# A change to a kernel

A Trainium2 kernel in raw Bass. Each change is traced through the code before it is run; then its result is given, and at the end why.

## The inputs

From the reference program:

~~~python
kernel_name = 'mk_lm_tower_d1_tok_ids1024_r4_3a3f6a'
~~~

The reference program's inputs, by name, type and shape:

~~~text
x: int32 [4, 512]
L0_tok_W: float32 [50257, 256]
L0_attn_Wq: float32 [256, 256]
L0_attn_bq: float32 [256]
L0_attn_Wk: float32 [256, 256]
L0_attn_bk: float32 [256]
L0_attn_Wv: float32 [256, 256]
L0_attn_bv: float32 [256]
L0_attn_Wo: float32 [256, 256]
L0_attn_bo: float32 [256]
L0_ffn_W_qkv: float32 [256, 768]
L0_ffn_b_qkv: float32 [768]
L0_ffn_W_gate: float32 [256, 8]
L0_ffn_b_gate: float32 [8]
L0_ffn_W_experts: float32 [8, 256, 256]
L0_ffn_b_experts: float32 [8, 256]
~~~

## The kernel

This version passes the check below. Parts that the changes do not touch are left out, as marked.

~~~python
from contextlib import ExitStack
import numpy as np
import concourse.bass as bass
from concourse import mybir
F32 = mybir.dt.float32
BF16 = mybir.dt.bfloat16
I32 = mybir.dt.int32
U32 = mybir.dt.uint32
ALU = mybir.AluOpType
ACT = mybir.ActivationFunctionType
AX = mybir.AxisListType
P = 128
B = 4
T = 512
NT = T // P
D = 256
NC = D // P
H = 16
HD = D // H
G = 4
GH = H // G
E = 8
TOP_K = 2
PARTS = 3
# ... lines 25 to 28 left out
KROWS = SHIFT_ROW + 2
VW = 32
VSTRIDE = 20
VCOLS = (H - 1) * VSTRIDE + VW
UNITS = G * NT
# ... lines 34 to 37 left out
LOCAL, FULL = 0, 1
# ... lines 39 to 46 left out
STAGES = ((LOCAL, 0), (LOCAL, 1), (LOCAL, 2), (FULL, 0), (LOCAL, 3), (FULL, 1), (FULL, 2), (FULL, 3))
LAST = len(STAGES) - 1
STAGE = {kb: s for s, kb in enumerate(STAGES)}
# ... lines 50 to 62 left out
HALF_SLOTS = 2 * UNITS
X_STEP = (6, 7)
Q_STEPS = {"first": (9, 10, 11, 12), "second": (10, 11, 14, 16), "later": (9, 11, 13, 15)}
V_STEPS = {"first": (13, 14), "second": (19, 21), LOCAL: (10, 12), FULL: (8, 8, 9, 10)}
# ... lines 67 to 72 stand in the diff
SPARSE = 2
PAIR_TILES = SPARSE * NT
EXPERT_TILES = 2 * PAIR_TILES + E
TILE_JOBS = EXPERT_TILES // 2
# ... lines 77 to 84 left out
def at(b, per_batch, k):
    return b * per_batch + k
# ... lines 87 to 91 left out
V_BEFORE = summed_before([len(V_STEPS[kind]) for kind in (LOCAL, FULL)])
# ... lines 93 to 103 left out
    kind = STAGES[s][0]
# ... lines 105 to 109 left out
    after = STAGES[s + 1][0]
    first, end = (-(-TILES[after] * LEAD[after] * (head - H + j) // LEAD[kind]) for j in (0, 1))
    return [(s + 1, k) for k in range(first, end)]
def gate_step_no(b, k):
    return GATE_STEPS * min(b, SPARSE) + DENSE_GATE_STEPS * max(b - SPARSE, 0) + k
# ... lines 115 to 139 left out
    kind = STAGES[s][0]
# ... lines 141 to 145 left out
def q_step(p):
    return Q_STEPS[("first", "second")[p] if p < 2 else "later"]
def v_step(p):
    return V_STEPS[("first", "second")[p] if p < 2 else STAGES[p][0]]
def prep_jobs(what, b, step):
    jobs = []
    if what in ("local", "full"):
# ... lines 153 to 165 left out
    if what == "experts":
        jobs += [(name, b, i) for name, first in (("xs", 0), ("ex", 2)) for i in range(TILE_JOBS)
                 if step == first + 2 * i]
    if what == "dense":
        jobs += [("dx", b, i) for i in range(DENSE_JOBS) if step == 2 * i]
    return jobs
def half_slot_jobs(s, t):
# ... lines 173 to 178 stand in the diff
        if t % 2 == 1 and output_turned(s, t // 2) is not None:
            jobs.append(("o", output_turned(s, t // 2), 0))
    for what, b, first in PREPS[s]:
        jobs += prep_jobs(what, b, t - first)
    return [job for job in jobs if job[0] not in READ_LATER] + [job for job in jobs if job[0] in READ_LATER]
def all_jobs():
    jobs = []
# ... lines 186 to 188 left out
JOBS = all_jobs()
JOB = {job: n for n, job in enumerate(JOBS)}
def tower(nc, x, tok_w, wq, bq, wk, bk, wv, bv, wo, bo, wqkv, bqkv, wg, bg, wexp, bexp, out):
    with ExitStack() as ctx:
        def sb(name, shape, dt=F32):
            return ctx.enter_context(nc.sbuf_tensor(name, shape, dt))
        def sem(name):
            return ctx.enter_context(nc.semaphore(name))
# ... lines 197 to 200 left out
        xT_local = sb("xT_local", [P, NC, T])
        xT_full = [sb(f"xT_full{k}", [P, NC, T]) for k in (0, 1)]
        AOT = xT_local
        w_q = sb("w_q", [P, NC, D])
        w_k = sb("w_k", [P, NC, D])
        w_v = sb("w_v", [P, NC, D])
        w_o = sb("w_o", [P, NC, D])
# ... lines 208 to 220 stand in the diff
        rest = sb("rest", [P, 2, T])
        QS = [sb(f"QS{k}", [P, H, T], BF16) for k in (0, 1)]
        KS = [sb(f"KS{k}", [P, H, T], BF16) for k in (0, 1)]
        VS = [sb(f"VS{k}", [P, NT, VCOLS]) for k in range(3)]
        prob = sb("prob", [P, 2, GH, T])
        prob_local = prob[:, :, :, :].rearrange("p s i (a w) -> p s a i w", a=2)
        OT = sb("OT", [P, T])
        AO = sb("AO", [P, NT, D])
# ... lines 229 to 236 left out
        ident_bf = sb("ident_bf", [P, P], BF16)
# ... lines 238 to 247 left out
        logit = sb("logit", [P, NT, E])
        neg_top = sb("neg_top", [P, NT])
        gexp = sb("gexp", [P, NT, E])
        gden = sb("gden", [P, NT])
# ... lines 252 to 261 stand in the diff
        comb = [sb(f"comb{k}", [P, NT, E]) for k in (0, 1)]
        sel = sb("sel", [P, PAIR_TILES, E], BF16)
        pick = sb("pick", [P, PAIR_TILES, TOP_K, E])
        picked = sb("picked", [P, PAIR_TILES, TOP_K, E])
        weight = sb("weight", [P, PAIR_TILES, TOP_K])
# ... lines 267 to 275 left out
        earlier = sb("earlier", [P, E, E])
# ... lines 277 to 285 left out
        SC = [ctx.enter_context(nc.psum_tensor(f"SC{i}", [P, T], F32)) for i in (0, 1)]
        ST = [ctx.enter_context(nc.psum_tensor(f"ST{i}", [P, T], F32)) for i in range(3)]
        OB = ctx.enter_context(nc.psum_tensor("OB", [P, T], F32))
# ... lines 289 to 294 left out
        s_w = sem("qkv_weights_loaded")
        s_w2 = sem("other_weights_loaded")
        s_const = sem("constants_set")
        s_zero = sem("zeros_set")
        s_ones = sem("ones_set")
# ... lines 300 to 304 left out
        s_xn = sem("xn")
# ... lines 306 to 312 left out
        s_v_ps = sem("v_in_psum")
        s_v = sem("v")
# ... lines 315 to 327 left out
        s_pv = sem("unit_times_v")
        s_OT = sem("OT")
# ... lines 330 to 335 stand in the diff
        s_wo_ps = sem("projected")
        s_h2 = sem("h2")
        s_gs = sem("gate_steps")
        s_gexp = sem("gate_exp")
        s_comb = sem("comb")
        s_comb_parts = sem("comb_parts")
        s_bias_parts = sem("expert_bias_parts")
        s_bias_stack = sem("expert_bias_stacked")
        s_comb_ps = sem("comb_turned")
        s_combT = sem("combT")
# ... lines 346 to 356 left out
        s_xsT = sem("xsT")
# ... lines 358 to 363 left out
        s_dense = sem("dense_output_added")
# ... lines 365 to 371 stand in the diff
        block = ctx.enter_context(nc.Block())
        def bank_of(job):
            return R[JOB[job] % 2]
        def xT_of(p):
            kind, b = STAGES[p]
            return xT_local if kind == LOCAL else xT_full[b % 2]
# ... lines 378 to 387 left out
        def stack(queue, p, m, third, of_k, written, groups=(0, 2)):
# ... lines 389 to 393 left out
            heads = slice(8 * m + GH * groups[0], 8 * m + GH * groups[1])
            part = scratch[p][2 * m + of_k][:, :, n, :].rearrange("r a n t -> r a (n t)")
            first, second = (product[of_k] for product in PRODUCTS[third])
            src = part[:, first:second + 1:second - first] if first < second else \
                part[:, first:first + 1].to_broadcast([HD, 2, part.shape[-1]])
            queue.dma_start((QS, KS)[of_k][p % 2][third:SHIFT_ROW:THIRDS, heads, :].rearrange("r n t -> r (n t)"), src)\
                .then_inc(s_stacked[p % 2][m] if p > 0 else s_first[2 * m + groups[0]], 16)
        @block.sync
        def _(sp):
            sp.dma_start(ids[:, :], x).then_inc(s_ids, 16)
            for dst, src in ((w_q, wq), (w_k, wk), (w_v, wv)):
                sp.dma_start(dst[:, :, :], src.rearrange("(c p) n -> p c n", p=P)).then_inc(s_w, 16)
# ... lines 406 to 425 stand in the diff
                        sp.wait_ge(s_part, at(p, 4, i + 1))
# ... lines 427 to 461 left out
                            load_weights(b, e)
# ... lines 463 to 469 stand in the diff
                if i == 0:
# ... lines 471 to 474 left out
                sp.dma_start(xs[i % X_RING][:, :, :],
# ... lines 476 to 530 left out
        def _(pool):
# ... lines 532 to 545 left out
            pool.wait_ge(s_zero, 6)
# ... lines 547 to 554 left out
            def expert_constants():
                pool.iota(tile_int[:, :], [[1, EXPERT_TILES]], base=0, channel_multiplier=0).then_inc(s_iota, 1)
# ... lines 557 to 562 stand in the diff
                pool.wait_ge(s_no, 3)
                pool.tensor_scalar(tile_slot[:, :], tile_no[:, :], float(P), None, ALU.mult).then_inc(s_no, 1)
                pool.affine_select(out=tri[:, :], in_=ones_bf[:, :], compare_op=ALU.is_gt, fill=0.0, base=0,
                                   pattern=[[1, P]], channel_multiplier=-1).then_inc(s_no, 1)
            def sort_rows(n):
# ... lines 568 to 571 left out
                pool.indirect_dma_start(
                    x_sorted, bass.IndirectOffsetOnAxis(ap=slots[:, b * NT + t, k:k + 1].bitcast(U32), axis=0),
                    xn_of(STAGE[FULL, b])[:, t, :], None).then_inc(s_sorted[b], 16)
# ... lines 575 to 598 left out
            def inv_std(p):
                pool.wait_ge(s_mv, at(p, 2, 2))
                pool.tensor_tensor(var_eps[:, :], var[:, :], eps[:, :], ALU.add).then_inc(s_eps, 1)
                pool.wait_ge(s_eps, p + 1)
                pool.tensor_tensor(rstd[:, :], var_eps[:, :], minus_half[:, :], ALU.pow).then_inc(s_rstd, 1)
            def third_part(p, i):
# ... lines 605 to 615 stand in the diff
                pool.affine_select(out=own, in_=own, compare_op=ALU.is_ge, fill=0.0, base=0,
                                   pattern=[[0, GH], [1, P]], channel_multiplier=-1).then_inc(s_masked, 1)
            def split_biases():
                pool.wait_ge(s_w2, 16 * OTHER_LOADS)
                pool.tensor_copy(bias_parts[:, 0, :], exp_bias).then_inc(s_bias_parts, 1)
# ... lines 621 to 624 left out
                pool.tensor_copy(bias_parts[:, 1, :], bias_rest).then_inc(s_bias_parts, 1)
# ... lines 626 to 645 left out
            def add_attention(b, g):
                pool.wait_ge(s_norm, G * STAGE[FULL, b] + g + 1)
# ... lines 648 to 652 left out
                pool.tensor_tensor(rows, rows, AF[:, :, columns], ALU.add).then_inc(s_yadd, 1)
            def prep(what, b, step):
                if what in ("local", "full"):
                    p = STAGE[(LOCAL, FULL)[what == "full"], b]
                    if step == (3 if p == 1 else 1):
                        inv_std(p)
# ... lines 659 to 666 stand in the diff
                    for n in range(PAIR_TILES * TOP_K):
                        if step == SCATTER_STEP + n:
# ... lines 669 to 677 left out
            for t in range(START_SLOTS):
# ... lines 679 to 686 left out
                if t == 16:
                    pool.wait_ge(s_w, 16 * QK_LOADS)
            for s in range(len(STAGES)):
                kind, b = STAGES[s]
                for u in range(UNITS):
                    if kind == LOCAL:
# ... lines 693 to 698 stand in the diff
                        if s >= STAGE[LOCAL, B - 1]:
# ... lines 700 to 703 left out
                    if group is not None and group < G * LAST and STAGES[group // G][0] == FULL:
# ... lines 705 to 708 left out
        def _(act):
            def first_part(p, i):
                kind = STAGES[p][0]
                act.wait_ge(s_qk_ps, at(p, 4, i + 1))
                if p > 0:
                    act.wait_ge(s_written[i // 2], 32 * PARTS * p)
                act.activation(parts[:, i, 0, :], bank_of(("q", p, i))[:, :], ACT.Identity,
                               bias=qk_bias[kind][:, i % 2, i // 2:i // 2 + 1]).then_inc(s_part1, 1)
            def second_part(p, i):
                act.wait_ge(s_rest, at(p, 4, i + 1))
                act.copy(parts[:, i, 1, :], rest[:, i % 2, :]).then_inc(s_part2, 1)
            def copy_x(p, c):
                kind, b = STAGES[p]
                act.wait_ge(s_x_ps, at(p, NC, c + 1))
                if kind == FULL and b > 1:
                    act.wait_ge(s_qk_ps, at(STAGE[FULL, b - 2], 4, 4))
                    act.wait_ge(s_v_ps, V_BEFORE[STAGE[FULL, b - 2] + 1])
                if kind == LOCAL and b == 3:
                    act.wait_ge(s_wo_ps, at(1, 2, 2))
# ... lines 728 to 733 stand in the diff
                    act.wait_ge(s_qk_ps, at(STAGE[LOCAL, b // 2 + 2], 4, 4))
                else:
                    act.wait_ge(s_wo_ps, at(b, 2, 0))
                act.copy(AOT[:, c, :], bank_of(("ao", b, c))[:, :]).then_inc(s_ao, 1)
            def copy_sorted(i):
# ... lines 739 to 741 left out
                act.copy(xsT[i % 2][:, :], bank_of(("xs", 0, i))[:, :]).then_inc(s_xsT, 1)
            def copy_shift(group):
# ... lines 744 to 746 left out
                turned = bank_of(("shift", group, 0))[:, :].bitcast(BF16)
                act.copy(shiftT[:, :], turned[0:2 * GH * NT, 0:P]).then_inc(s_shT, 1)
# ... lines 749 to 753 left out
            def exps(s, u, e):
# ... lines 755 to 757 left out
                if e == 0:
                    of_local = kind == LOCAL and not (u < 2 and s > 0 and STAGES[s - 1][0] == FULL)
                    behind = 4 if of_local else 2
                    if unit >= behind:
                        act.wait_ge(s_pv, unit - behind + 1)
                act.wait_ge(s_st_ps, n + 1)
                src = ST[n % 3]
                if kind == FULL:
                    act.activation(prob[:, u % 2, e, :], src[:, :], ACT.Exp, scale=SCALE).then_inc(s_prob, 1)
                else:
                    w = 2 * P if u % NT < NT - 1 else P
                    act.activation(prob_local[:, u % 2, u // 2 % 2, 2 * e:2 * e + 2, 0:w],
                                   src[:, :].rearrange("p (i w) -> p i w", i=2)[:, :, 0:w],
                                   ACT.Exp, scale=SCALE).then_inc(s_prob, 1)
            def prep(what, b, step):
                if what in ("local", "full"):
                    p = STAGE[(LOCAL, FULL)[what == "full"], b]
                    for c in range(NC):
                        if step == X_STEP[c]:
                            copy_x(p, c)
                    if what == "full" and step == GATE_STEP + 1:
                        act.wait_ge(s_gs, gate_step_no(b, 6))
                        act.activation(gexp[:, :, :], logit[:, :, :], ACT.Exp).then_inc(s_gexp, 1)
                    for i in range(4):
                        if step == q_step(p)[i] + (1 if p == 0 else 2):
                            second_part(p, i)
                    for i in range(4):
                        if step == q_step(p)[i]:
                            first_part(p, i)
                    if what == "full" and step == COMB_STEP:
                        act.wait_ge(s_comb_ps, b + 1)
# ... lines 789 to 795 stand in the diff
                            copy_AO(b, c)
# ... lines 797 to 800 left out
            act.wait_ge(s_zero, 2)
            act.activation(first_exp[:, :], eps[:, :], ACT.Exp)
            act.wait_ge(s_w, 16 * QK_LOADS)
# ... lines 804 to 837 left out
        def _(dve):
# ... lines 839 to 858 left out
            def norm_apply(p, t):
# ... lines 860 to 864 left out
                dve.tensor_scalar(xn_of(p)[:, t, :], h[:, b * NT + t, :], mean[:, t:t + 1], rstd[:, t:t + 1],
                                  ALU.subtract, ALU.mult).then_inc(s_xn, 1)
            def leave_rest(p, i):
# ... lines 868 to 871 left out
                dve.scalar_tensor_tensor(out=rest[:, i % 2, :], in0=bank_of(("q", p, i))[:, :],
# ... lines 873 to 891 stand in the diff
                head, i = k // n, k % n
                r = ROWS_BEFORE[s] + k
                own_max, bank = neg_max[s % 2], SC[r % 2]
                dve.wait_ge(s_sc_ps, r + 1)
                if kind == FULL:
                    dve.tensor_reduce(own_max[:, i, head:head + 1], bank[:, :], AX.X, ALU.max,
                                      negate=True).then_inc(s_max, 1)
                elif i == 0:
                    for w in (0, 1):
                        first, last = window_columns(w)
                        dve.tensor_reduce(own_max[:, w, head:head + 1], bank[:, first:last], AX.X, ALU.max,
                                          negate=True).then_inc(s_max, 1)
# ... lines 904 to 924 left out
            def normalise(group):
# ... lines 926 to 931 left out
                dve.reciprocal(rden[:, :, :], o[:, :, :, HD]).then_inc(s_rden, 1)
                dve.wait_ge(s_rden, group + 1)
                attention_before(s, g)
                dst = (AO, AF)[kind][:, :, g * GH * HD:(g + 1) * GH * HD]
# ... lines 936 to 938 left out
            def add_projected(b, j):
                dve.wait_ge(s_hb, at(b, NT, NT))
                dve.wait_ge(s_wo_ps, at(b, 2, j + 1))
                rows = h[:, b * NT + 2 * j:b * NT + 2 * j + 2, :]
                dve.tensor_tensor(rows, bank_of(("wo", b, j))[:, :].rearrange("p (t n) -> p t n", t=2), rows,
                                  ALU.add).then_inc(s_h2, 1)
            def gate_step(b, ins, k):
                ins.then_inc(s_gs, 1)
                dve.wait_ge(s_gs, gate_step_no(b, k))
            def gate_logits(b):
                dve.wait_ge(s_gs, gate_step_no(b, NT))
                gate_step(b, dve.tensor_reduce(neg_top[:, :], logit[:, :, :], AX.X, ALU.max, negate=True), 5)
                gate_step(b, dve.tensor_tensor(logit[:, :, :], logit[:, :, :],
                                               neg_top[:, :].unsqueeze(2).to_broadcast([P, NT, E]), ALU.add), 6)
            def gate_weights(b, quarter):
                by_e = gexp[:, :, :].unsqueeze(3).to_broadcast([P, NT, E, E])
                by_j = gexp[:, :, :].unsqueeze(2).to_broadcast([P, NT, E, E])
                if quarter == 0:
                    dve.wait_ge(s_gexp, b + 1)
                    gate_step(b, dve.tensor_reduce(gden[:, :], gexp[:, :, :], AX.X, ALU.add), 7)
                    dve.reciprocal(grec[:, :], gden[:, :])
                    dve.tensor_tensor(above[:, :, :, :], by_j, by_e, ALU.is_gt)
                if quarter == 1:
                    gate_step(b, dve.tensor_tensor(equal[:, :, :, :], by_j, by_e, ALU.is_equal), 8)
                    gate_step(b, dve.tensor_tensor(equal[:, :, :, :], equal[:, :, :, :],
                                                   before[:, :, :].unsqueeze(1).to_broadcast([P, NT, E, E]),
                                                   ALU.mult), 9)
                if quarter == 2:
                    gate_step(b, dve.tensor_tensor(above[:, :, :, :], above[:, :, :, :], equal[:, :, :, :],
                                                   ALU.add), 10)
                    gate_step(b, dve.tensor_reduce(rank[:, :, :], above[:, :, :, :], AX.X, ALU.add), 11)
                if quarter == 3:
                    gate_step(b, dve.scalar_tensor_tensor(out=chosen[:, :, :], in0=rank[:, :, :],
                                                          scalar=TOP_K - 0.5, in1=gexp[:, :, :], op0=ALU.is_lt,
                                                          op1=ALU.mult), 12)
                    dve.tensor_tensor(comb[b % 2][:, :, :], chosen[:, :, :],
                                      grec[:, :].unsqueeze(2).to_broadcast([P, NT, E]), ALU.mult).then_inc(s_comb, 1)
                if quarter == 4 and b < SPARSE:
                    tiles = slice(b * NT, (b + 1) * NT)
                    dve.wait_ge(s_comb, b + 1)
                    dve.tensor_scalar(sel[:, tiles, :], rank[:, :, :], TOP_K - 0.5, None, ALU.is_lt).then_inc(s_sel, 1)
                    for k in range(TOP_K):
                        gate_step(b, dve.tensor_scalar(pick[:, tiles, k, :], rank[:, :, :], float(k), None,
                                                       ALU.is_equal), 13 + k)
                    gate_step(b, dve.tensor_tensor(picked[:, tiles, :, :], pick[:, tiles, :, :],
                                                   comb[b % 2][:, :, :].unsqueeze(2).to_broadcast([P, NT, TOP_K, E]),
                                                   ALU.mult), 15)
                    gate_step(b, dve.tensor_reduce(weight[:, tiles, :], picked[:, tiles, :, :], AX.X, ALU.add), 16)
            def route_step(ins, k):
                ins.then_inc(s_route, 1)
                dve.wait_ge(s_route, k)
            def expert_blocks():
                dve.wait_ge(s_route_ps, 1)
                dve.wait_ge(s_no, 5)
                cols = bank_of(("route", 0, 0))[:, 0:(PAIR_TILES + 1) * E].rearrange("p (t e) -> p t e", e=E)
                route_step(dve.tensor_tensor(
                    over[:, :, :], cols[:, PAIR_TILES, :].unsqueeze(2).to_broadcast([P, E, BLOCKS]),
# ... lines 996 to 1044 left out
            def add_outputs(b, t):
# ... lines 1046 to 1050 left out
                for k in range(TOP_K):
                    if k > 0:
                        dve.wait_ge(s_moe, 2 * n + k)
                    dve.scalar_tensor_tensor(out=rows, in0=y[n % len(y)][:, k, :],
                                             scalar=weight[:, n, k:k + 1], in1=rows,
                                             op0=ALU.mult, op1=ALU.add).then_inc(s_moe, 1)
            def prep(what, b, step):
                if what in ("local", "full"):
                    p = STAGE[(LOCAL, FULL)[what == "full"], b]
# ... lines 1060 to 1062 left out
                    if step == 1:
                        mean_var(p)
                    if step in (3, 4):
# ... lines 1066 to 1073 stand in the diff
                        if what == "full" and step == GATE_STEP + 3 + 2 * quarter:
                            gate_weights(b, quarter)
# ... lines 1076 to 1088 left out
            def half_slot(s, t, rows):
                for name, of, i in half_slot_jobs(s, t - 1):
                    if name == "q":
# ... lines 1092 to 1097 stand in the diff
                        keep_outputs(i)
                    if name == "dx":
                        add_expert(of, i)
# ... lines 1101 to 1106 left out
            def set_ones(k):
                dve.memset(KS[k][SHIFT_ROW:KROWS, :, :].bitcast(F32), TWO_ONES).then_inc(s_ones, 1)
            for k in range(2):
                set_ones(k)
            for t in range(START_SLOTS):
                half_slot(START, t, first_rows(t))
                if t == VS_ONES:
                    for v in VS:
# ... lines 1115 to 1120 stand in the diff
                    quarters = [rows[i * len(rows) // 4:(i + 1) * len(rows) // 4] for i in range(4)]
                    for step in quarters[0]:
# ... lines 1123 to 1132 left out
            dve.tensor_tensor(rows, rows, AF[:, :, columns], ALU.add).then_inc(s_yadd, 1)
        @block.tensor
        def _(pe):
            def claim(job):
                n = JOB[job]
                if n >= 2:
                    name, of, i = JOBS[n - 2]
                    if name == "shift":
# ... lines 1141 to 1146 stand in the diff
                        pe.wait_ge(s_rest, at(of, 4, i + 1))
                    if name == "v":
                        pe.wait_ge(s_v, V_BEFORE[of] + i + 1)
                        if STAGES[of][0] == FULL:
                            pe.wait_ge(s_gs, gate_step_no(STAGES[of][1], i + 1))
                    if name == "ao":
                        pe.wait_ge(s_ao, at(of, NC, i + 1))
                    if name == "wo":
                        pe.wait_ge(s_h2, at(of, 2, i + 1))
                    if name == "comb":
                        pe.wait_ge(s_combT, of + 1)
                    if name == "eb":
                        pe.wait_ge(s_yb, at(of, 2, i + 1))
                    if name == "route":
                        pe.wait_ge(s_route, 5)
                    if name == "xs":
                        pe.wait_ge(s_xsT, i + 1)
                    if name == "ex":
                        pe.wait_ge(s_ys, i + 1)
                    if name == "dx":
                        pe.wait_ge(s_dense, at(of - SPARSE, NT * E, 2 * (i + 1)))
                return bank_of(job)
# ... lines 1169 to 1171 left out
            def turn_x(p, c):
                bank = claim(("x", p, c))
                for t in range(NT):
                    pe.wait_ge(s_xn, at(p, NT, t + 1))
                    mm = pe.transpose(bank[:, t * P:(t + 1) * P], xn_of(p)[:, t, c * P:(c + 1) * P], ident[:, :])
                mm.then_inc(s_x_ps, 1)
            def project_qk(p, i, between):
# ... lines 1179 to 1182 left out
                for c in range(NC):
# ... lines 1184 to 1187 left out
                    mm = pe.matmul(bank[:, :], w, xT_of(p)[:, c, :], start=(c == 0), stop=(c == NC - 1))
                mm.then_inc(s_qk_ps, 1)
            def project_v(p, j, between):
                kind = STAGES[p][0]
                bank = claim(("v", p, j))
                if kind == FULL:
                    pe.wait_ge(s_xT, at(p, NC, NC))
                for t in (j,) if kind == FULL else (2 * j, 2 * j + 1):
                    if t == 2 * j + 1:
                        between()
                    for c in range(NC):
                        w = w_v[:, c, :] if kind == LOCAL else w_qkv[:, c, 2 * D:3 * D + E]
                        first = t % 2 * D if kind == LOCAL else 0
                        mm = pe.matmul(bank[:, first:first + w.shape[-1]], xT_of(p)[:, c, t * P:(t + 1) * P], w,
                                       start=(c == 0), stop=(c == NC - 1))
                mm.then_inc(s_v_ps, 1)
# ... lines 1204 to 1222 stand in the diff
                for t in range(NT):
                    mm = pe.transpose(bank[:, t * P:(t + 1) * P], AO[:, t, c * P:(c + 1) * P], ident[:, :])
                mm.then_inc(s_ao_ps, 1)
            def project_out(b, j, between):
                bank = claim(("wo", b, j))
                pe.wait_ge(s_ao, at(b, NC, NC))
                for t in (2 * j, 2 * j + 1):
                    if t == 2 * j + 1:
                        between()
                    for c in range(NC):
                        mm = pe.matmul(bank[:, (t % 2) * D:(t % 2 + 1) * D], AOT[:, c, t * P:(t + 1) * P], w_o[:, c, :],
                                       start=(c == 0), stop=(c == NC - 1))
                mm.then_inc(s_wo_ps, 1)
            def count_rows():
                bank = claim(("route", 0, 0))
# ... lines 1238 to 1242 left out
                for t in range(PAIR_TILES):
                    mm = pe.matmul(cols[:, t + 1:, :], ones_bf[:, :],
# ... lines 1245 to 1269 left out
            def dense_expert(b, i, between):
# ... lines 1271 to 1274 left out
                for t in (first, first + 1):
                    if t == first + 1:
                        between()
                    for c in range(NC):
                        mm = pe.matmul(bank[:, t % 2 * D:(t % 2 + 1) * D], xT_full[b % 2][:, c, t * P:(t + 1) * P],
                                       w_exp[n % W_RING][:, c, :], start=(c == 0), stop=(c == NC - 1))
                mm.then_inc(s_ex_ps, 1)
            def turn_shift(group):
                turned = claim(("shift", group, 0))[:, :].bitcast(BF16)
# ... lines 1284 to 1286 left out
            def turn_O(group):
                bank = claim(("o", group, 0))
                pe.wait_ge(s_OT, group + 1)
                for t in range(NT):
                    mm = pe.transpose(bank[:, t * P:(t + 1) * P], OT[:, t * P:(t + 1) * P], ident[:, :])
                mm.then_inc(s_OT_ps, 1)
            def half_slot(s, t, rows):
# ... lines 1294 to 1297 left out
                for n, (name, of, i) in enumerate(half_slot_jobs(s, t)):
                    if n == 2:
                        between()
                    if name == "shift":
# ... lines 1302 to 1307 stand in the diff
                        project_qk(of, i, between)
                    if name == "v":
                        project_v(of, i, between)
                    if name == "ao":
                        turn_AO(of, i)
# ... lines 1313 to 1426 left out
def kernel(**inputs):
# ... lines 1428 to 1431 left out
    for name in _INS:
# ... lines 1433 to 1437 left out
        args.append(nc.dram_tensor(f"in_{name}", a.shape, mybir.dt.from_np(a.dtype), kind="ExternalInput").ap())
# ... lines 1439 to 1442 left out
~~~

## The check

Each version is built for the chip and then run in the instruction-level simulator with its race detector on. The run must end, and the outputs must be finite and agree with the reference within bounds. A version can fail by a data race, a semaphore race, a deadlock, NaN or inf, wrong values, a read of memory that it has not written, or a refusal by the build. The simulator fills memory that was never written with NaN and refuses most reads of bytes that still belong to an earlier tile.

## Change 1, to the kernel above

~~~diff
--- before.py
+++ after.py
@@ -67,6 +67,9 @@
 GATE_STEP, COMB_STEP, EB_STEP = 10, 22, (25, 27)
 SPLIT_STEP = 20
 BIAS_PRODUCTS = ((0, 0), (0, 1), (0, 2), (1, 0), (1, 1), (2, 0))
+BIAS_ROWS = E + 1
+STACK_ROWS = len(BIAS_PRODUCTS) * E + PARTS
+BO_SLOT = 5
 AO_STEP, WO_STEP = (2, 6), (8, 9)
 GATE_STEPS, DENSE_GATE_STEPS = 16, 12
 READ_LATER = ("q", "ex", "dx", "o", "eb", "route")
@@ -173,6 +176,8 @@
     if s > START and t < 0:
         s, t = s - 1, (START_SLOTS if s == 0 else HALF_SLOTS) + t
     jobs = [("shift", 0, 0)] if s == START and t == START_SHIFT else []
+    if (s, t) == (0, 1):
+        jobs.append(("bo", 0, 0))
     if s > START:
         if t % 2 == shift_half(s, t // 2) and shift_turned(s, t // 2) is not None:
             jobs.append(("shift", shift_turned(s, t // 2), 0))
@@ -208,13 +213,14 @@
         w_qkv = sb("w_qkv", [P, NC, 3 * D + E])
         w_exp = [w_q, w_k, w_v] + [sb(f"w_exp{k}", [P, NC, D]) for k in range(W_RING - 3)]
         xs = [sb(f"xs{k}", [P, 2, D]) for k in range(X_RING)]
-        exp_bias, bias_rest = (xs[k][0:E, 0, :] for k in (1, 2))
-        bias_parts = xs[0][0:E, :, :].bitcast(BF16).rearrange("e j n -> e (j n)")[:, 0:PARTS * D]\
+        exp_bias, bias_rest = (xs[k][0:BIAS_ROWS, 0, :] for k in (1, 2))
+        bias_parts = xs[0][0:BIAS_ROWS, :, :].bitcast(BF16).rearrange("e j n -> e (j n)")[:, 0:PARTS * D]\
             .rearrange("e (a n) -> e a n", a=PARTS)
         xsT = [sb(f"xsT{k}", [P, 2 * NC * P]) for k in (0, 1)]
         ys = [sb(f"ys{k}", [P, 2, D]) for k in range(Y_RING)]
         qk_bias = [sb(f"qk_bias{k}", [P, 2, NC]) for k in (0, 1)]
-        v_bias = [sb(f"v_bias{k}", [P, D]) for k in (0, 1)]
+        bv_cols = sb("bv_cols", [P, NC])
+        bv_wide = xsT[1][:, 0:NC * P].rearrange("p (c m) -> p c m", c=NC)
         o_bias = sb("o_bias", [P, D])
         gate_bias = sb("gate_bias", [P, E])
         parts = sb("parts", [P, 4, PARTS, T], BF16)
@@ -252,10 +258,12 @@
         grec = sb("grec", [P, NT])
         above = sb("above", [P, NT, E, E])
         equal = sb("equal", [P, NT, E, E])
-        comb_parts = sb("comb_parts", [P, NT, len(BIAS_PRODUCTS), E], BF16)
+        comb_stack = sb("comb_stack", [P, NT, STACK_ROWS], BF16)
+        comb_ones = comb_stack[:, :, STACK_ROWS - PARTS:STACK_ROWS]
+        comb_parts = comb_stack[:, :, 0:STACK_ROWS - PARTS].rearrange("p t (n e) -> p t n e", e=E)
         comb_rest = sb("comb_rest", [P, NT, E])
-        combT = sb("combT", [len(BIAS_PRODUCTS) * E, T], BF16)
-        bias_stack = sb("bias_stack", [len(BIAS_PRODUCTS) * E, D], BF16)
+        combT = sb("combT", [STACK_ROWS, T], BF16)
+        bias_stack = sb("bias_stack", [STACK_ROWS, D], BF16)
         before = sb("before", [P, E, E])
         rank = sb("rank", [P, NT, E])
         chosen = sb("chosen", [P, NT, E])
@@ -330,6 +338,9 @@
         s_OT_ps = sem("OT_turned")
         s_rden = sem("reciprocals")
         s_norm = sem("group_normalised")
+        s_bv = sem("bv_widened")
+        s_bo_ps = sem("bv_projected")
+        s_bo = sem("bo_complete")
         s_hb = sem("bo_added")
         s_ao_ps = sem("AO_turned")
         s_ao = sem("AOT")
@@ -365,7 +376,7 @@
         s_w_dense = [sem(f"dense_weights{k}") for k in range(W_RING)]
         s_yadd = sem("attention_added")
         s_out = sem("output_written")
-        QK_LOADS, OTHER_LOADS = 9, 10
+        QK_LOADS, OTHER_LOADS = 8, 12
         STACK_PIECES = 2 * THIRDS
         STACK_LOADS = 16 * STACK_PIECES
         STACK_SLOT = 2
@@ -406,20 +417,20 @@
             for j, src in enumerate((bq, bk)):
                 for c in range(NC):
                     sp.dma_start(qk_bias[LOCAL][:, j, c:c + 1], src[c * P:(c + 1) * P].unsqueeze(1)).then_inc(s_w, 16)
-            for dst, src in ((v_bias[LOCAL], bv), (o_bias, bo)):
-                sp.dma_start(dst[:, :], src.rearrange("(a n) -> a n", a=1).to_broadcast([P, D])).then_inc(s_w, 16)
+            sp.dma_start(o_bias[:, :], bo.rearrange("(a n) -> a n", a=1).to_broadcast([P, D])).then_inc(s_w, 16)
             sp.wait_ge(s_rows[0], 16 * NT)
             sp.dma_start(w_o[:, :, :], wo.rearrange("(c p) n -> p c n", p=P)).then_inc(s_w2, 16)
+            for c in range(NC):
+                sp.dma_start(bv_cols[:, c:c + 1], bv[c * P:(c + 1) * P].unsqueeze(1)).then_inc(s_w2, 16)
             sp.dma_start(w_qkv[:, :, 0:3 * D], wqkv.rearrange("(c p) n -> p c n", p=P)).then_inc(s_w2, 16)
             sp.dma_start(w_qkv[:, :, 3 * D:3 * D + E], wg.rearrange("(c p) n -> p c n", p=P)).then_inc(s_w2, 16)
             for j in range(2):
                 for c in range(NC):
                     sp.dma_start(qk_bias[FULL][:, j, c:c + 1], bqkv[j * D + c * P:j * D + (c + 1) * P].unsqueeze(1))\
                         .then_inc(s_w2, 16)
-            sp.dma_start(v_bias[FULL][:, :], bqkv[2 * D:3 * D].rearrange("(a n) -> a n", a=1).to_broadcast([P, D]))\
-                .then_inc(s_w2, 16)
             sp.dma_start(gate_bias[:, :], bg.rearrange("(a n) -> a n", a=1).to_broadcast([P, E])).then_inc(s_w2, 16)
-            sp.dma_start(exp_bias, bexp).then_inc(s_w2, 16)
+            sp.dma_start(exp_bias[0:E, :], bexp).then_inc(s_w2, 16)
+            sp.dma_start(exp_bias[E:BIAS_ROWS, :], bqkv[2 * D:3 * D].rearrange("(a n) -> a n", a=1)).then_inc(s_w2, 16)
             def write_parts(p, m):
                 for i in (2 * m, 2 * m + 1):
                     for a, s_part in enumerate((s_part1, s_part2, s_part3)):
@@ -463,7 +474,10 @@
             def stack_biases():
                 sp.wait_ge(s_bias_parts, 4)
                 for n, (_, a) in enumerate(BIAS_PRODUCTS):
-                    sp.dma_start(bias_stack[n * E:(n + 1) * E, :], bias_parts[:, a, :]).then_inc(s_bias_stack, 16)
+                    sp.dma_start(bias_stack[n * E:(n + 1) * E, :], bias_parts[0:E, a, :]).then_inc(s_bias_stack, 16)
+                for a in range(PARTS):
+                    n = STACK_ROWS - PARTS + a
+                    sp.dma_start(bias_stack[n:n + 1, :], bias_parts[E:BIAS_ROWS, a, :]).then_inc(s_bias_stack, 16)
             def zero_sorted(j):
                 sp.dma_start(x_sorted[j * P:(j + 1) * P, :], ys[0][:, 0, :]).then_inc(s_filled, 16)
             def load_sorted(i):
@@ -557,6 +571,7 @@
                 pool.iota(row_int[:, :], [[0, 1]], base=0, channel_multiplier=1).then_inc(s_iota, 1)
                 pool.memset(ys[0][:, 0, :], 0.0).then_inc(s_iota, 1)
                 pool.memset(ones_bf[:, :], 1.0).then_inc(s_no, 1)
+                pool.memset(comb_ones, 1.0).then_inc(s_zero, 1)
                 pool.wait_ge(s_iota, 3)
                 pool.tensor_copy(tile_no[:, :], tile_int[:, :]).then_inc(s_no, 1)
                 pool.tensor_copy(row_no[:, :], row_int[:, :]).then_inc(s_no, 1)
@@ -605,11 +620,12 @@
                 pool.wait_ge(s_part2, at(p, 4, i + 1))
                 pool.tensor_tensor(parts[:, i, 2, :], rest[:, i % 2, :], parts[:, i, 1, :],
                                    ALU.subtract).then_inc(s_part3, 1)
-            def add_bo(b):
-                pool.wait_ge(s_xn, at(STAGE[LOCAL, b], NT, NT))
-                for t in range(NT):
-                    pool.tensor_tensor(h[:, b * NT + t, :], h[:, b * NT + t, :], o_bias[:, :], ALU.add)\
-                        .then_inc(s_hb, 1)
+            def add_bo(n):
+                if n == 0:
+                    pool.wait_ge(s_bo, 1)
+                if n % NT == 0:
+                    pool.wait_ge(s_xn, at(STAGE[LOCAL, n // NT], NT, NT))
+                pool.tensor_tensor(h[:, n, :], h[:, n, :], o_bias[:, :], ALU.add).then_inc(s_hb, 1)
             def mask(s, u):
                 pool.wait_ge(s_prob, SCORES_BEFORE[s] + BANKS[LOCAL] * (u + 1))
                 own = prob_local[:, u % 2, u // 2 % 2, :, 0:P]
@@ -659,8 +675,9 @@
                     for i in range(4):
                         if step == q_step(p)[i] + 3:
                             third_part(p, i)
-                    if what == "local" and step == (24 if p == 0 else q_step(p)[3] + 4):
-                        add_bo(b)
+                    if what == "local" and p > 1 and step == q_step(p)[3] + 4:
+                        for t in range(NT):
+                            add_bo(b * NT + t)
                     if what == "full" and step == SPLIT_STEP:
                         split_comb(b)
                 if what == "route":
@@ -693,6 +710,8 @@
                         mask(s, u)
                     if (s, u) == (0, 4):
                         gather(3)
+                    if s == 0 and BO_SLOT <= u < BO_SLOT + 2 * NT:
+                        add_bo(u - BO_SLOT)
                     if (s, u) == (0, 12):
                         split_biases()
                     for t in (2 * u, 2 * u + 1):
@@ -728,6 +747,17 @@
                 elif kind == LOCAL and b > 0:
                     act.wait_ge(s_qk_ps, at(p, 4, 0))
                 act.copy(xT_of(p)[:, c, :], bank_of(("x", p, c))[:, :]).then_inc(s_xT, 1)
+            def store_v(p, j):
+                kind = STAGES[p][0]
+                act.wait_ge(s_v_ps, V_BEFORE[p] + j + 1)
+                if p == 0:
+                    act.wait_ge(s_ones, 5)
+                if p >= 3:
+                    act.wait_ge(s_pv, UNITS * (p - 2))
+                bank, tiles = bank_of(("v", p, j)), 1 if kind == FULL else 2
+                heads = VS[p % 3][:, tiles * j:tiles * (j + 1), 0:H * VSTRIDE].rearrange("p t (n v) -> p t n v", n=H)
+                act.copy(heads[:, :, :, 0:HD],
+                         bank[:, 0:tiles * D].rearrange("p (t n d) -> p t n d", t=tiles, n=H)).then_inc(s_v, 1)
             def copy_AO(b, c):
                 act.wait_ge(s_ao_ps, at(b, NC, c + 1))
                 if b in (0, 2):
@@ -789,7 +819,10 @@
                         if b > 0:
                             act.wait_ge(s_eb_ps, at(b, 2, 0))
                         turned = bank_of(("comb", b, 0))[:, :].bitcast(BF16)
-                        act.copy(combT[:, :], turned[0:len(BIAS_PRODUCTS) * E, 0:T]).then_inc(s_combT, 1)
+                        act.copy(combT[:, :], turned[0:STACK_ROWS, 0:T]).then_inc(s_combT, 1)
+                    for j, first in enumerate(v_step(p)):
+                        if step == first:
+                            store_v(p, j)
                 if what == "out":
                     for c in range(NC):
                         if step == AO_STEP[c]:
@@ -873,19 +906,14 @@
                                          scalar=qk_bias[kind][:, i % 2, i // 2:i // 2 + 1],
                                          in1=parts[:, i, 0, :], op0=ALU.add, op1=ALU.subtract)\
                     .then_inc(s_rest, 1)
-            def store_v(p, j):
-                kind = STAGES[p][0]
+            def store_logits(p, j):
                 dve.wait_ge(s_v_ps, V_BEFORE[p] + j + 1)
-                if p >= 3:
-                    dve.wait_ge(s_pv, UNITS * (p - 2))
-                bank, tiles = bank_of(("v", p, j)), 1 if kind == FULL else 2
-                heads = VS[p % 3][:, tiles * j:tiles * (j + 1), 0:H * VSTRIDE].rearrange("p t (n v) -> p t n v", n=H)
-                dve.tensor_tensor(heads[:, :, :, 0:HD],
-                                  bank[:, 0:tiles * D].rearrange("p (t n d) -> p t n d", t=tiles, n=H),
-                                  v_bias[kind][:, :].rearrange("p (o n d) -> p o n d", o=1, n=H)
-                                  .to_broadcast([P, tiles, H, HD]), ALU.add).then_inc(s_v, 1)
-                if kind == FULL:
-                    dve.tensor_tensor(logit[:, j, :], bank[:, D:D + E], gate_bias[:, :], ALU.add).then_inc(s_gs, 1)
+                dve.tensor_tensor(logit[:, j, :], bank_of(("v", p, j))[:, D:D + E], gate_bias[:, :], ALU.add)\
+                    .then_inc(s_gs, 1)
+            def complete_bo():
+                dve.wait_ge(s_w, 16 * QK_LOADS)
+                dve.wait_ge(s_bo_ps, 1)
+                dve.tensor_tensor(o_bias[:, :], bank_of(("bo", 0, 0))[:, 0:D], o_bias[:, :], ALU.add).then_inc(s_bo, 1)
             def maxima(s, k):
                 kind = STAGES[s][0]
                 n = TILES[kind]
@@ -1066,8 +1094,8 @@
                         norm_apply(p, 2 * (step - 3))
                         norm_apply(p, 2 * (step - 3) + 1)
                     for j, first in enumerate(v_step(p)):
-                        if step == first:
-                            store_v(p, j)
+                        if what == "full" and step == first:
+                            store_logits(p, j)
                     if what == "full" and step == GATE_STEP:
                         gate_logits(b)
                     for quarter in range(5):
@@ -1092,6 +1120,8 @@
                         leave_rest(of, i)
                     if name == "o":
                         normalise(of)
+                    if name == "bo":
+                        complete_bo()
                     if name == "eb":
                         add_biases(of, i)
                     if name == "ex":
@@ -1115,6 +1145,7 @@
                         dve.memset(v[:, :, :], 1.0).then_inc(s_ones, 1)
                     dve.wait_ge(s_ones, 5)
             dve.wait_ge(s_w2, 16 * OTHER_LOADS)
+            dve.tensor_copy(bv_wide, bv_cols[:, :].unsqueeze(2).to_broadcast([P, NC, P])).then_inc(s_bv, 1)
             for s in range(len(STAGES)):
                 for u in range(UNITS):
                     rows = rows_beside(s, u)
@@ -1141,6 +1172,8 @@
                         pe.wait_ge(s_shT, of + 1)
                     if name == "o":
                         pe.wait_ge(s_norm, of + 1)
+                    if name == "bo":
+                        pe.wait_ge(s_bo, 1)
                     if name == "x":
                         pe.wait_ge(s_xT, at(of, NC, i + 1))
                     if name == "q":
@@ -1204,19 +1237,26 @@
             def turn_comb(b):
                 turned = claim(("comb", b, 0))[:, :].bitcast(BF16)
                 pe.wait_ge(s_comb_parts, at(b, 4, 4))
+                if b == 0:
+                    pe.wait_ge(s_zero, 7)
                 for t in range(NT):
-                    mm = pe.transpose(turned[0:len(BIAS_PRODUCTS) * E, t * P:(t + 1) * P],
-                                      comb_parts[:, t, :, :].rearrange("p n e -> p (n e)"), ident_bf[:, :])
+                    mm = pe.transpose(turned[0:STACK_ROWS, t * P:(t + 1) * P], comb_stack[:, t, :], ident_bf[:, :])
                 mm.then_inc(s_comb_ps, 1)
             def expert_bias(b, j):
                 bank = claim(("eb", b, j))
                 pe.wait_ge(s_combT, b + 1)
                 if b == 0:
-                    pe.wait_ge(s_bias_stack, 16 * len(BIAS_PRODUCTS))
+                    pe.wait_ge(s_bias_stack, 16 * (len(BIAS_PRODUCTS) + PARTS))
                 for t in (2 * j, 2 * j + 1):
                     mm = pe.matmul(bank[:, (t % 2) * D:(t % 2 + 1) * D], combT[:, t * P:(t + 1) * P], bias_stack[:, :],
                                    start=True, stop=True)
                 mm.then_inc(s_eb_ps, 1)
+            def project_bv():
+                bank = claim(("bo", 0, 0))
+                pe.wait_ge(s_bv, 1)
+                for c in range(NC):
+                    mm = pe.matmul(bank[:, 0:D], bv_wide[:, c, :], w_o[:, c, :], start=(c == 0), stop=(c == NC - 1))
+                mm.then_inc(s_bo_ps, 1)
             def turn_AO(b, c):
                 bank = claim(("ao", b, c))
                 pe.wait_ge(s_norm, G * STAGE[LOCAL, b] + 2 * (c + 1))
@@ -1302,6 +1342,8 @@
                         turn_shift(of)
                     if name == "o":
                         turn_O(of)
+                    if name == "bo":
+                        project_bv()
                     if name == "x":
                         turn_x(of, i)
                     if name == "q":
~~~

### Trace

1. The diff in order, without judgement.
 - Constants: `BIAS_ROWS` = 9, `STACK_ROWS` = 6·8+3 = 51, `BO_SLOT` = 5.
 - A job `("bo", 0, 0)` at stage 0, half slot 1.
 - `exp_bias`, `bias_rest` and `bias_parts` grow to 9 rows. `v_bias` goes; `bv_cols` and `bv_wide` (in `xsT[1]`) come.
 - `comb_stack` [P,4,51] replaces `comb_parts`, which becomes a view; `combT` and `bias_stack` get 51 rows.
 - Semaphores `s_bv`, `s_bo_ps`, `s_bo`; load counts 8 and 12.
 - SP loads `bv_cols` and puts the full V bias in row 8; three more stack DMAs.
 - Pool sets `comb_ones`; `add_bo` is split by tile.
 - ACT takes `store_v`; DVE keeps `store_logits`, gains `complete_bo` and the widening copy.
 - PE gains `project_bv`, a claim case, and 51-row turning.

2. Do the load counts agree? `s_w` has 3 weights, 4 `qk_bias` pieces and `o_bias`: 8, so 128. `s_w2` has `w_o` 1, `bv_cols` 2, `w_qkv` 1, `wg` 1, `qk_bias` 4, `gate_bias` 1, experts 1, row 8 1: 12, so 192. Both match.

3. Is dropping the V bias exact? Local attention divides by the sum of the same probabilities through the ones column, so a bias on V adds `bv` to each normalised row. The projection then adds `bv @ wo`. `project_bv` has `bv_wide[k,c,m] = bv[c*128+k]`, two K=128 matmuls with start on c=0 and stop on c=1, giving the same 256-column row on all 128 partitions. `complete_bo` adds it to `o_bias` once. For full attention, `AF` is added straight into output rows, so its bias may join the expert bias sum; rows 48 to 50 multiply ones by the three parts of the bias. The algebra holds.

4. Who writes `bv_wide` before PE reads it? DVE waits `s_w2` 192, copies and increments `s_bv`; PE waits `s_bv` 1. That also covers `w_o`. `xsT[1]` is otherwise written for sorted tiles by `copy_sorted`, in the later expert jobs. `complete_bo` waits `s_w` 128 and `s_bo_ps` 1. The claim of the job two later waits `s_bo` 1, so its bank is not overwritten early.

5. Could `bo` hang? PE issues it at (0,1); DVE reads it at its half slot (0,2), because it walks `half_slot_jobs(s, t - 1)`. The widening copy precedes the stage loop on DVE. `complete_bo` waits only for `s_w` and for PE work issued before it. Pool waits `s_bo` at unit 5, half slot 10. No cycle appears.

6. `add_bo`: units 5 to 12 give n = 0 to 7. n=0 waits `s_xn` 4, n=4 waits `s_xn` 8, because `STAGE[LOCAL,1]` is 1. p=2 gives n = 8 to 11, and p=4 gives n = 12 to 15. `s_hb` reaches 16 in all, the largest `at(b, NT, NT)` in `add_projected`; which tiles a lower count covers depends on the placement of Pool's calls in PREPS, which is left out. The normalisation's reads of `h` are ordered before the writes.

7. Are the nine-row bias operands written? Rows 0 to 7 come from `bexp`, row 8 from `bqkv[512:768]`, both under `s_w2`. Pool waits `16 * OTHER_LOADS`. Its operands start at partition 0. SP waits `s_bias_parts` 4, then six DMAs fill rows 0 to 47 and three fill 48, 49, 50. PE waits 16·9 = 144. Lines 471 to 474, which hold the first sorted load's waits, are left out, so the reuse of `xs[0]` cannot be judged there.

8. `comb_ones` is columns 48 to 50 of each tile. Its memset raises `s_zero` after Pool's `wait_ge(s_zero, 6)`, as the definitions are placed; the calls are left out. PE waits 7 before turning b=0. Later splits write only columns 0 to 47, so the ones remain. Each transpose writes 51 partitions of 128 bf16 columns, an even run on a 4-byte boundary, so the PSUM pairing rule in the Trainium skill's PSUM page is kept. ACT copies 51 rows, and the matmul has K=51 on both operands.

9. `store_v` on ACT against the ones memset of `VS`: p=0 waits `s_ones` 5, the two `KS` memsets and three `VS` ones. Later stages follow on the same engine. `VS` reuse for p=3 waits `s_pv` 16, and for p=7 waits 80; these are old units. PE's reads still go by `s_v`, whose count is unchanged: one per job.

10. Does the move create a cycle on ACT? At full step 9, ACT runs `first_part` for q0 and then `store_v` for v2. A q0 claim that needed v2 drained would hang. The placement of q and v jobs is in lines 153 to 165, left out, with PREPS, so the printed lines do not show such an adjacency. For p=0, V steps 13 and 14 follow the first parts at 9 to 12.

11. For a full V bank, ACT reads `bank[:, 0:D]` and DVE reads `bank[:, D:D + E]`, both after only `s_v_ps`, besides ACT's `s_pv` wait on PE. Are those unordered accesses? Yes. The bytes are disjoint, 0 to 1023 and 1024 to 1055, and both accesses only read, so no value can differ by order. The next PE write is held by both `s_v` and `s_gs` in `claim`. The Trainium skill's PSUM page, however, says that two engines reading one bank and quadrant together raise a collision on silicon. Nothing printed separates them; this remains open as a bank conflict, depending on whether the race detector counts reads against reads.

12. Does DVE still order `logit`? `store_logits` increments `s_gs` once for each of four tiles, and `gate_logits` waits for NT. The previous ACT `exp` read of `logit` was followed by `s_gexp`, which DVE waited on before the later gate steps, so reuse is ordered.

13. Weighing: counts, algebra, bias rows, ones and bank claims close. The riskiest new access is the pair of full V bank reads in step 11. Later overwriting is closed by the `s_v` and `s_gs` waits in `claim`, but the reads themselves are open as a PSUM conflict. With no writer in the pair, the forecast is narrowly a pass, with a data race as the main alternative and a claim cycle behind it.

Verdict before the run: it passes the check (chance of passing: 60 in 100).

### Result

The version failed with a data race.

~~~text
PsumBankConflict: PSUM bank conflict (core 0): DVE READ(R1) and the earlier Activation READ(R1) both use PSUM bank 7, partitions 0-31, and nothing orders them: the earlier instruction is Activation instruction #109 and engine DVE is only synchronized with Activation instructions through #107.
Prior Instruction I-1871 : ACT TensorCopy wait:S[unit_times_v]>=16 out=[dt.float32@VS0_set:[[1328, 128], [20, 16], [1, 16]]] in=[dt.float32@R1_set:[[512, 128], [1, 256]]]  update:S[v]++1
Current Instruction I-3404 : DVE TensorTensor wait:S[v_in_psum]>=7 out=[dt.float32@logit_set:[[32, 128], [1, 8]]] in=[dt.float32@R1_set+256:[[512, 128], [1, 8]], dt.float32@gate_bias_set:[[8, 128], [1, 8]]] op=AluOpType.add  update:S[gate_steps]++1
~~~

## Trying a fix

Step 11 already found this pair. DVE #3404 in `store_logits` reads R1+256 after `s_v_ps` 7, while ACT #109 in `store_v` reads bank 7; DVE knows ACT only through #107. Count 7 is p=3, j=0. DVE must wait for that job's `s_v`.

~~~diff
--- before.py
+++ after.py
@@ -909,4 +909,5 @@
             def store_logits(p, j):
                 dve.wait_ge(s_v_ps, V_BEFORE[p] + j + 1)
+                dve.wait_ge(s_v, V_BEFORE[p] + j + 1)
                 dve.tensor_tensor(logit[:, j, :], bank_of(("v", p, j))[:, D:D + E], gate_bias[:, :], ALU.add)\
                     .then_inc(s_gs, 1)
~~~

Only `store_v` on ACT raises `s_v`, once per job, so count `V_BEFORE[p] + j + 1` orders the two reads for every full tile, and `claim` still holds the next write. The new risk is a cycle, if ACT needs later DVE work before that copy. The printed `second_part` and `gexp` waits come later, and `claim` already needed both drains. Left-out lines and a later hidden fault, such as the reuse of `xs[0]`, keep some doubt. Chance of passing: 84 in 100.

The patched version deadlocked.

~~~text
DeadlockException: Deadlock detected!
simulate(): machine quiescent with 7 timeline(s) still parked — deadlock:
  Core 0: PE waits for ACT, ACT waits for PE.
  Core 0: PE is stuck at I-7586 (EventSemaphore, just before kernel.py:1222): v (Sem124) is 22 and must be >= 23. ACT I-2584 (TensorCopy, kernel.py:759) would add 1, but comes 3 instructions after I-2580, where ACT is stuck; 1 more instruction would add to it.
  Core 0: ACT is stuck at I-2580 (EventSemaphore, just before kernel.py:734): qk_in_psum (Sem118) is 28 and must be >= 29. PE I-7588 (Matmult, kernel.py:1222) would add 1, but comes 2 instructions after I-7586, where PE is stuck; 3 more instructions would add to it.
[cut]
~~~

### A second try, on top of the first

The first try's race is gone; a cycle of ACT and PE, which the change itself left and the race hid, now shows. `V_BEFORE` is 20 for p=7, so `s_v` 23 is its V tile 2; `s_qk_ps` 29 is `at(7, 4, 1)`, q 0. PE stands in `claim` for that q, whose bank tile 2 holds. ACT stands in `first_part(7, 0)` waiting for the q, three instructions before the `store_v` copy that frees the bank. Both fall on step 9: `V_STEPS[FULL]` is (8, 8, 9, 10) and later q steps begin at 9. The change put the `store_v` loop last in ACT's `prep`; in the kernel above DVE drained the tile independently of that wait. The repair must drain V before ACT waits for q, so the loop moves just ahead of `first_part`. Step 10 of the trace described this adjacency.

~~~diff
--- before.py
+++ after.py
@@ -812,4 +812,7 @@
                         if step == q_step(p)[i] + (1 if p == 0 else 2):
                             second_part(p, i)
+                    for j, first in enumerate(v_step(p)):
+                        if step == first:
+                            store_v(p, j)
                     for i in range(4):
                         if step == q_step(p)[i]:
@@ -821,7 +824,4 @@
                         turned = bank_of(("comb", b, 0))[:, :].bitcast(BF16)
                         act.copy(combT[:, :], turned[0:STACK_ROWS, 0:T]).then_inc(s_combT, 1)
-                    for j, first in enumerate(v_step(p)):
-                        if step == first:
-                            store_v(p, j)
                 if what == "out":
                     for c in range(NC):
~~~

ACT had already reached `first_part(7, 0)`, and PE had issued V tile 2 before the q claim, so the moved copy can run and raise `s_v` to 23. DVE then passes its own wait and raises `s_gs`, which the same claim needs. Among the V and q steps only 9 is shared, so no other pair changes order. The remaining risk is a later claim on tile 3, or a fault in the expert part that no run has reached. Chance of passing: 83 in 100.

The patched version passed the check.

The pass confirms that both faults are gone and no other shows; the version was not run on a chip. The `s_v` wait orders the two reads, the moved loop breaks the cycle, and nothing of the change is undone. Given up is the overlap of each logits add with ACT's copy. The first try's "DVE #3404" is I-3404; the second's "that no run has reached" guesses at left-out lines.

## Why change 1 failed

The Trainium skill's PSUM page decides the case: ScalarE and VectorE reads of one bank and quadrant collide even at disjoint columns. The old `store_v` made both reads on DVE's one queue. On the chip the failing version could therefore give wrong values or error 1004 (not run).

The second fault is a wait placed ahead of its own release: an in-order engine must drain a bank before it waits for the result that PE will write into it.

The trace in hindsight. Step 11 found the exact pair of reads, "both after only `s_v_ps`". It went wrong in saying that because both only read, no value can differ by order, and in leaving the matter to whether the checker counts reads. The skill page it cited counts reads against reads and says that colliding readers mostly get wrong data.

Step 13 then ranked a pass first on "no writer in the pair" and named the `s_v` and `s_gs` waits in `claim`. Those hold back only the next PE write and do not order the two readers. Its statement that the bank claims close was also wrong: the claim of q0 waits for the drain of v2, and ACT makes that drain only after its wait for q0. The printed code showed the race beforehand.

Step 10 named the right pair for the second fault, q0 and v2, and the order on ACT that would hang. It left this open because the job placement is left out, and the first run stopped before showing it. The order on ACT was printed and could have been turned round without knowing the placement, as the patched version does. The load counts of 8 and 12, the 144 for the bias stack, and the `s_pv` values hold.

To carry over. When one of several reads of the same PSUM bank and quadrant moves to another engine, look for a wait between the two readers, even if both only read and their columns are disjoint. A wait that protects the bank from its next writer does not supply it. Then check that the new engine makes its read before any wait for work that needs the bank free.
